# Low-half splitting of the next batch's input shared between VectorE and GpSimd, and a per-tile, three-engine final LayerNorm for the last token group of the MLP

A Trainium2 kernel in raw Bass, reviewed for correctness before it was run.

## The reference

~~~python
import numpy as np
import jax
import jax.numpy as jnp
def _softmax(x, axis=-1):
    return jax.nn.softmax(x, axis=axis)
def _gelu(x):
    return jax.nn.gelu(x, approximate=True)
def _silu(x):
    return jax.nn.silu(x)
def _sigmoid(x):
    return jax.nn.sigmoid(x)
def _layernorm(x, axis=-1, eps=1e-05):
    m = jnp.mean(x, axis=axis, keepdims=True)
    v = jnp.var(x, axis=axis, keepdims=True)
    return (x - m) / jnp.sqrt(v + eps)
def _scatter_add(tgt, idx, src, axis=0):
    return tgt.at[idx].add(src)
def _segment_sum(src, seg, n):
    return jax.ops.segment_sum(src, seg, n)
kernel_name = 'mk_seq_postln_d1_jaxref_r4_e3a5a5'
def setup_inputs(seed: int=0):
    np.random.seed(seed)
    _w = jnp.asarray
    def _L0_attn_setup():
        import jax, jax.numpy as jnp
        import numpy as np
        import math
        HIDDEN = 1024
        N_HEADS = 32
        N_KV_HEADS = 8
        HEAD_DIM = HIDDEN // N_HEADS
        GROUPS = N_HEADS // N_KV_HEADS
        ROPE_THETA = 10000.0
        TOKEN_BUDGET = 128
        INIT_BUDGET = 128
        RECENT_BUDGET = 128
        CHUNK = 16
        B, S = (1, 512)
        def _rotate_half(x):
            x1, x2 = jnp.split(x, 2, axis=-1)
            return jnp.concatenate([-x2, x1], axis=-1)
        def _rope(seq_len, dtype):
            inv_freq = 1.0 / ROPE_THETA ** (jnp.arange(0, HEAD_DIM, 2, dtype=jnp.float32) / HEAD_DIM)
            freqs = jnp.arange(seq_len, dtype=jnp.float32)[:, None] * inv_freq[None, :]
            emb = jnp.concatenate([freqs, freqs], axis=-1)
            return (jnp.cos(emb).astype(dtype), jnp.sin(emb).astype(dtype))
        key = jax.random.key(seed)
        ks = jax.random.split(key, 5)
        sc = 0.02
        return {'hidden_states': jax.random.normal(ks[0], (B, S, HIDDEN), dtype=jnp.float32), 'wq': jax.random.normal(ks[1], (N_HEADS * HEAD_DIM, HIDDEN), dtype=jnp.float32) * sc, 'wk': jax.random.normal(ks[2], (N_KV_HEADS * HEAD_DIM, HIDDEN), dtype=jnp.float32) * sc, 'wv': jax.random.normal(ks[3], (N_KV_HEADS * HEAD_DIM, HIDDEN), dtype=jnp.float32) * sc, 'wo': jax.random.normal(ks[4], (HIDDEN, N_HEADS * HEAD_DIM), dtype=jnp.float32) * sc}
    _L0_attn_in = _L0_attn_setup()
    def _L0_ffn_setup():
        import jax, jax.numpy as jnp
        import numpy as np
        GROUP_SIZE = 128
        def dequantize(imatrix, scales, zeros, group_size, out_dtype):
            rs = jnp.repeat(scales, group_size, axis=0)
            rz = jnp.repeat(zeros, group_size, axis=0)
            return ((imatrix.astype(rs.dtype) - rz.astype(rs.dtype)) * rs).astype(out_dtype)
        key = jax.random.key(seed)
        ks = jax.random.split(key, 10)
        H, I, G = (1024, 3584, GROUP_SIZE)
        B, S = (4, 512)
        x = jax.random.normal(ks[0], (B, S, H), dtype=jnp.float32)
        gate_w = jax.random.randint(ks[1], (H, I), 0, 16, dtype=jnp.int32)
        gate_z = jax.random.randint(ks[2], (H // G, I), 0, 16, dtype=jnp.int32)
        gate_s = jax.random.uniform(ks[3], (H // G, I), dtype=jnp.float32) * 0.01
        up_w = jax.random.randint(ks[4], (H, I), 0, 16, dtype=jnp.int32)
        up_z = jax.random.randint(ks[5], (H // G, I), 0, 16, dtype=jnp.int32)
        up_s = jax.random.uniform(ks[6], (H // G, I), dtype=jnp.float32) * 0.01
        down_w = jax.random.randint(ks[7], (I, H), 0, 16, dtype=jnp.int32)
        down_z = jax.random.randint(ks[8], (I // G, H), 0, 16, dtype=jnp.int32)
        down_s = jax.random.uniform(ks[9], (I // G, H), dtype=jnp.float32) * 0.01
        return {'x': x, 'gate_w': gate_w, 'gate_z': gate_z, 'gate_s': gate_s, 'up_w': up_w, 'up_z': up_z, 'up_s': up_s, 'down_w': down_w, 'down_z': down_z, 'down_s': down_s}
    _L0_ffn_in = _L0_ffn_setup()
    _d = {'L0_attn_hidden_states': _L0_attn_in['hidden_states'], 'L0_attn_wq': _L0_attn_in['wq'], 'L0_attn_wk': _L0_attn_in['wk'], 'L0_attn_wv': _L0_attn_in['wv'], 'L0_attn_wo': _L0_attn_in['wo'], 'L0_ffn_gate_w': _L0_ffn_in['gate_w'], 'L0_ffn_gate_z': _L0_ffn_in['gate_z'], 'L0_ffn_gate_s': _L0_ffn_in['gate_s'], 'L0_ffn_up_w': _L0_ffn_in['up_w'], 'L0_ffn_up_z': _L0_ffn_in['up_z'], 'L0_ffn_up_s': _L0_ffn_in['up_s'], 'L0_ffn_down_w': _L0_ffn_in['down_w'], 'L0_ffn_down_z': _L0_ffn_in['down_z'], 'L0_ffn_down_s': _L0_ffn_in['down_s']}
    _x0 = _d['L0_attn_hidden_states']
    _d['L0_attn_hidden_states'] = jax.random.normal(jax.random.fold_in(jax.random.key(seed), 1), (4, 512, 1024), dtype=_x0.dtype)
    del _x0
    return _d
def reference(L0_attn_hidden_states, L0_attn_wq, L0_attn_wk, L0_attn_wv, L0_attn_wo, L0_ffn_gate_w, L0_ffn_gate_z, L0_ffn_gate_s, L0_ffn_up_w, L0_ffn_up_z, L0_ffn_up_s, L0_ffn_down_w, L0_ffn_down_z, L0_ffn_down_s):
    def _L0_attn_ref(hidden_states, wq, wk, wv, wo):
        import jax, jax.numpy as jnp
        import numpy as np
        import math
        HIDDEN = 1024
        N_HEADS = 32
        N_KV_HEADS = 8
        HEAD_DIM = HIDDEN // N_HEADS
        GROUPS = N_HEADS // N_KV_HEADS
        ROPE_THETA = 10000.0
        TOKEN_BUDGET = 128
        INIT_BUDGET = 128
        RECENT_BUDGET = 128
        CHUNK = 16
        B, S = (1, 512)
        def _rotate_half(x):
            x1, x2 = jnp.split(x, 2, axis=-1)
            return jnp.concatenate([-x2, x1], axis=-1)
        def _rope(seq_len, dtype):
            inv_freq = 1.0 / ROPE_THETA ** (jnp.arange(0, HEAD_DIM, 2, dtype=jnp.float32) / HEAD_DIM)
            freqs = jnp.arange(seq_len, dtype=jnp.float32)[:, None] * inv_freq[None, :]
            emb = jnp.concatenate([freqs, freqs], axis=-1)
            return (jnp.cos(emb).astype(dtype), jnp.sin(emb).astype(dtype))
        b, s, _ = hidden_states.shape
        dtype = hidden_states.dtype
        NEG = jnp.finfo(dtype).min
        q = (hidden_states @ wq.T).reshape(b, s, N_HEADS, HEAD_DIM).transpose(0, 2, 1, 3)
        k = (hidden_states @ wk.T).reshape(b, s, N_KV_HEADS, HEAD_DIM).transpose(0, 2, 1, 3)
        v = (hidden_states @ wv.T).reshape(b, s, N_KV_HEADS, HEAD_DIM).transpose(0, 2, 1, 3)
        cos, sin = _rope(s, dtype)
        q = q * cos[None, None] + _rotate_half(q) * sin[None, None]
        k = k * cos[None, None] + _rotate_half(k) * sin[None, None]
        k = jnp.repeat(k, GROUPS, axis=1)
        v = jnp.repeat(v, GROUPS, axis=1)
        scores = jnp.einsum('bhqd,bhkd->bhqk', q, k) / math.sqrt(HEAD_DIM)
        q_pos = jnp.arange(s)[:, None]
        k_pos = jnp.arange(s)[None, :]
        causal = k_pos <= q_pos
        masked = jnp.where(causal[None, None], scores, NEG)
        pad = -s % CHUNK
        padded = jnp.pad(masked, ((0, 0), (0, 0), (0, 0), (0, pad)), constant_values=NEG)
        n_chunks = (s + pad) // CHUNK
        chunk_max = padded.reshape(b, N_HEADS, s, n_chunks, CHUNK).max(axis=-1)
        k_top = min(max(3, TOKEN_BUDGET // CHUNK), n_chunks)
        _, topk_idx = jax.lax.top_k(chunk_max, k_top)
        chunk_mask = jnp.any(topk_idx[..., None] == jnp.arange(n_chunks), axis=-2)
        tok_mask = jnp.repeat(chunk_mask, CHUNK, axis=-1)[..., :s]
        init_mask = k_pos < INIT_BUDGET
        recent_mask = k_pos > q_pos - RECENT_BUDGET
        allowed = causal[None, None] & (tok_mask | init_mask[None, None] | recent_mask[None, None])
        final = jnp.where(allowed, scores, NEG)
        attn = jax.nn.softmax(final, axis=-1)
        out = jnp.einsum('bhqk,bhkd->bhqd', attn, v)
        out = out.transpose(0, 2, 1, 3).reshape(b, s, N_HEADS * HEAD_DIM)
        return out @ wo.T
    def _L0_ffn_ref(x, gate_w, gate_z, gate_s, up_w, up_z, up_s, down_w, down_z, down_s):
        import jax, jax.numpy as jnp
        import numpy as np
        GROUP_SIZE = 128
        def dequantize(imatrix, scales, zeros, group_size, out_dtype):
            rs = jnp.repeat(scales, group_size, axis=0)
            rz = jnp.repeat(zeros, group_size, axis=0)
            return ((imatrix.astype(rs.dtype) - rz.astype(rs.dtype)) * rs).astype(out_dtype)
        dt = x.dtype
        gate_proj = dequantize(gate_w, gate_s, gate_z, GROUP_SIZE, dt)
        up_proj = dequantize(up_w, up_s, up_z, GROUP_SIZE, dt)
        down_proj = dequantize(down_w, down_s, down_z, GROUP_SIZE, dt)
        gate = jax.nn.silu(jnp.dot(x, gate_proj))
        up = jnp.dot(x, up_proj)
        return jnp.dot(gate * up, down_proj)
    x = L0_attn_hidden_states
    x = _layernorm(x + _L0_attn_ref(x, L0_attn_wq, L0_attn_wk, L0_attn_wv, L0_attn_wo), axis=-1)
    x = _layernorm(x + _L0_ffn_ref(x, L0_ffn_gate_w, L0_ffn_gate_z, L0_ffn_gate_s, L0_ffn_up_w, L0_ffn_up_z, L0_ffn_up_s, L0_ffn_down_w, L0_ffn_down_z, L0_ffn_down_s), axis=-1)
    return x
_drawn_inputs = setup_inputs
def setup_inputs(seed=0):
    import zlib
    import numpy as np
    out = dict(_drawn_inputs(seed))
    spreads = {}
    factors = {}
    for name, (base, spread) in spreads.items():
        noise = np.random.default_rng([zlib.crc32(name.encode()), seed]).standard_normal(out[name].shape)
        drawn = base * np.exp(spread * noise) if base else spread * noise
        out[name] = jnp.asarray(drawn.astype(out[name].dtype))
    for name, factor in factors.items():
        out[name] = (out[name] * factor).astype(out[name].dtype)
    return out
~~~

## The kernel before

This version passed the check below.

Parts that the change does not touch are left out, as marked.

~~~python
from contextlib import ExitStack
import numpy as np
import concourse.bass as bass
from concourse import mybir
F32 = mybir.dt.float32
F16 = mybir.dt.float16
I32 = mybir.dt.int32
ALU = mybir.AluOpType
ACT = mybir.ActivationFunctionType
AX = mybir.AxisListType
P = 128
BATCH, SEQ, HID = 4, 512, 1024
TOK = BATCH * SEQ
HEADS, KV_HEADS = 32, 8
HD = HID // HEADS
PER_KV = HEADS // KV_HEADS
KV = KV_HEADS * HD
QKV = HID + 2 * KV
KT = HID // P
SEQ_TILES = SEQ // P
CHUNK = 16
BLOCK_CHUNKS = P // CHUNK
N_CHUNKS = SEQ // CHUNK
TOP = 8
INNER = 3584
IC = 256
MLP_CHUNKS = INNER // IC
UNITS = 12
UW = 512
EPS = 1e-5
W_SCALE = 256.0
X1_SCALE = 16.0
MASKED = -30000.0
TAKEN = 3.0e38
TAKEN_OVER = 1.0e38
PARTS = ((0, 0), (0, 1), (1, 0))
X_CREDIT = 8
PROJ_READ_CREDIT = 2
S_CREDIT = 3
ST_CREDIT = 37
EXP_CREDIT = 2
ONE = 1
EDGE_CREDIT = 2
W_SLOTS = 3
STAGE_DMAS = 12
STAGE_COUNT = 16 * STAGE_DMAS
RAW_SLOTS = 2
FIRST_SLOTS = 4
SCALED_CREDIT = 2
def hold(eng, passed):
    eng.sem_inc(passed, 1)
def host_constants():
# ... lines 53 to 57 left out
    cos = np.tile(np.cos(both) * unscale, (PER_KV, 1))
    sin = np.tile(np.sin(both) * sign * unscale, (PER_KV, 1))
# ... lines 60 to 77 left out
class ChunkWeights:
    def __init__(self, nc, space, semaphore, w_units, z_units, s_units):
# ... lines 80 to 98 left out
        self.unit_in = [semaphore(f"unit_in{i}") for i in range(FIRST_SLOTS)]
        self.spread_done = semaphore("spread_done")
        self.centred = semaphore("centred")
        self.scaled = semaphore("scaled")
        self.hi_done = semaphore("hi_done")
        self.lo_done = semaphore("lo_done")
        self.passed = semaphore("unit_passed")
# ... lines 106 to 125 left out
    def spread(self, pool, c, k):
        self.wait_loaded(pool, c, k)
        pool.wait_ge(self.scaled, c * UNITS + k + 1)
        hold(pool, self.passed)
        self.nc.gpsimd.partition_broadcast(self.z_all[:, k % 2, :], self.row(c, k, 0).bitcast(I32), channels=P).then_inc(self.spread_done, 1)
        self.nc.gpsimd.partition_broadcast(self.s_all[:, k % 2, :], self.row(c, k, 1), channels=P).then_inc(self.spread_done, 1)
    def scale(self, dve, c, k):
        raw = self.staged(c, k)
        w = raw.bitcast(F32)
        dve.wait_ge(self.spread_done, c * (2 * UNITS) + 2 * k + 2)
        self.wait_loaded(dve, c, k)
        self.nc.vector.tensor_tensor(w, raw, self.z_all[:, k % 2, :], ALU.subtract).then_inc(self.centred, 1)
        dve.wait_ge(self.centred, c * UNITS + k + 1)
        self.nc.vector.scalar_tensor_tensor(out=w, in0=w, scalar=W_SCALE, in1=self.s_all[:, k % 2, :], op0=ALU.mult,
                                            op1=ALU.mult).then_inc(self.scaled, 1)
    def high(self, act, c, s, k):
        act.wait_ge(self.scaled, c * UNITS + k + 1 + SCALED_CREDIT)
        self.nc.scalar.activation(self.sets[s][0][:, k, :], self.staged(c, k).bitcast(F32), ACT.Copy).then_inc(self.hi_done, 1)
    def low(self, dve, c, s, k):
        dve.wait_ge(self.hi_done, c * UNITS + k + 1)
        self.nc.vector.tensor_tensor(self.sets[s][1][:, k, :], self.staged(c, k).bitcast(F32), self.sets[s][0][:, k, :],
                                     ALU.subtract).then_inc(self.lo_done, 1)
def attention(nc, xT, x, wqkvT, woT, rotary, const16, const32, x1, shared, units):
    with ExitStack() as ctx:
        sb = lambda name, shape, dt: ctx.enter_context(nc.sbuf_tensor(name, shape, dt))
        sem = lambda name: ctx.enter_context(nc.semaphore(name))
# ... lines 152 to 188 left out
        bank = [ctx.enter_context(nc.psum_tensor(f"bank{i}", [P, 512], F32)) for i in range(8)]
# ... lines 190 to 238 left out
        BODY_QUERIES = KV_HEADS - 3
        PROJ = HEAD + BODY_QUERIES + 2 * SEQ_TILES
        ROPES = 10
        QUERY_ROPE = (1, 2, 4, 5, 6, 7, 8, 9)
        HEAD_ROPE = {K0: 0, Q0: 1, Q1: 2, K1: 3, Q2: 4}
# ... lines 244 to 247 left out
        FIRST_HEAD = (K0, V0, V0 + 1, V0 + 2, V0 + 3, Q0, Q1, K1, Q2)
        FIRST_BANK = (0, 1, 2, 3, 4, 5, 6, 7, 5)
        def head_bank(i):
            return bank[5] if i < V0 or i % 2 == 1 else bank[3]
        UNITS_SPREAD = {KV_HEADS - 2: (0, 1), KV_HEADS - 1: (2, 3)}
        UNITS_BEFORE = 4
        def output_bank(n):
            return bank[5] if n % 2 == 0 else bank[3]
        BESIDE_OUTPUT = {0: (0, 1, 2), 2: (3, 4, 5), 3: (6, 7, 8), 5: (9, 10)}
        S_UNITS = [(0, range(4)), (1, range(2)), (1, range(2, 4))] + [(i, range(j, j + 1)) for i in (2, 3) for j in range(4)]
        GROUP_S = len(S_UNITS)
        ROW_UNITS = [sum(1 for i, _ in S_UNITS if i <= row) for row in range(SEQ_TILES)]
        PIECES = (((0, 0),), ((0, 1), (384, 3)), ((0, 2),))
        PIECE_AT, PIECE_N = (0, 512, 1024), (512, 512, 256)
        KEY_AT = (0, 512, 1024, 512 + 384)
        GROUP_ST = PER_KV * len(PIECES)
        def w_place(u):
# ... lines 265 to 267 left out
            return W_SLOTS + u % 2, 0, y[:, u % 2, :]
        def x_tile(kt):
            return xin[:, kt, :] if kt < 4 else y[:, (kt - 4) // 2, (kt % 2) * SEQ:(kt % 2 + 1) * SEQ]
        block = ctx.enter_context(nc.Block())
        @block.sync
        def _(sp):
            def load_x(b):
                sp.wait_ge(x_lo, b * KT + KT)
                hold(sp, passed)
                for kt in range(KT):
                    sp.dma_start(x_tile(kt), xT[b, kt * P:(kt + 1) * P, :]).then_inc(x_loaded[kt], 16)
            def send(b, n, query, keys, first=False):
                s = n % 2
# ... lines 281 to 291 left out
            def load_w(u):
# ... lines 293 to 295 left out
                elif u >= W_SLOTS:
                    sp.wait_ge(x_lo, KT + X_CREDIT)
                kt = u % KT
                src = wqkvT[kt * P:(kt + 1) * P, :] if u < KT else woT[kt * P:(kt + 1) * P, :]
                sp.dma_start(to, src).then_inc(w_loaded[s], 16)
            for kt in range(KT):
                sp.dma_start(x_tile(kt), xT[0, kt * P:(kt + 1) * P, :]).then_inc(x_loaded[kt], 16)
                load_w(kt)
            sp.dma_start(c16[:, :], const16).then_inc(const_in, 16)
# ... lines 305 to 325 left out
            def batch(b, more):
# ... lines 327 to 333 left out
                if more:
                    sp.wait_ge(x_lo, (b + 1) * KT + KT + X_CREDIT)
                    hold(sp, passed)
                for s in range(2):
# ... lines 338 to 363 left out
        def _(pool):
# ... lines 365 to 369 left out
            for s in range(2):
                pool.sem_inc(stage_sent[s], STAGE_COUNT)
                pool.sem_inc(y_stored[s], 16)
            nc.gpsimd.memset(power[:, :], -0.5).then_inc(pool_set, 1)
            nc.gpsimd.memset(ones[:, :], 1.0).then_inc(pool_set, 1)
            nc.gpsimd.memset(zero[:, :], 0.0).then_inc(pool_set, 1)
            nc.gpsimd.memset(bias[:, :, :, :], 0.0).then_inc(pool_set, 1)
            pool.wait_ge(pool_set, 4)
            pool.wait_ge(const_in, 48)
            def rotate(b, n, tile):
                pool.wait_ge(proj_read, tile + 1 + PROJ_READ_CREDIT)
                nc.gpsimd.tensor_tensor(r_sin[:, :], r_sin[:, :], rot[:, 1, :], ALU.mult).then_inc(sin_done, 1)
                pool.wait_ge(sin_done, b * ROPES + n + 1)
                nc.gpsimd.tensor_tensor(r_out[:, :], r_cos[:, :], r_sin[:, :], ALU.add).then_inc(rotated, 1)
                pool.wait_ge(rot_hi, b * ROPES + n + 1)
                nc.gpsimd.tensor_tensor(stage[:, n % 2, 1, :], r_out[:, :], stage[:, n % 2, 0, :], ALU.subtract).then_inc(stage_full, 1)
            def edges(b, g, i):
                pool.wait_ge(edge_ready, b * (2 * KV_HEADS) + 2 * g + i - 1)
                pool.wait_ge(st_done, b * (KV_HEADS * GROUP_ST) + (g - 1) * GROUP_ST + ST_CREDIT)
                nc.gpsimd.tensor_tensor(edge_diag[:, g % 2, i - 2, :, :], ident.unsqueeze(1).broadcast_to([P, PER_KV, P]),
                                        edge[:, i % 2, :].unsqueeze(2).broadcast_to([P, PER_KV, P]), ALU.mult).then_inc(edge_done, 1)
            for i in (K0, Q0, Q1, K1, Q2):
                rotate(0, HEAD_ROPE[i], FIRST_HEAD.index(i))
            for i in (2, 3):
                edges(0, 0, i)
            def batch(b, more):
                def low(g):
                    pool.wait_ge(o_done, b * KV_HEADS + g + 1)
                    nc.gpsimd.tensor_tensor(ot[1][:, g, :], o_norm[:, :], ot[0][:, g, :], ALU.subtract).then_inc(ot_done, 1)
                def spread(ks):
                    for k in ks:
                        units.spread(pool, 0, k)
                    pool.wait_ge(units.spread_done, 2 * ks[-1] + 2)
                def norm_power(t):
                    s = t % 2
                    pool.wait_ge(var_done, b * SEQ_TILES + t + 1)
                    nc.gpsimd.tensor_tensor(rstd[:, s:s + 1], var_eps[:, s:s + 1], power[:, :], ALU.pow).then_inc(rstd_done, 1)
                for g in range(KV_HEADS):
                    if g:
                        low(g - 1)
                    if g + 1 < KV_HEADS:
                        for i in (2, 3):
                            edges(b, g + 1, i)
                    if g < BODY_QUERIES:
                        rotate(b, QUERY_ROPE[g + 3], body_tiles(b) + g)
                    elif more:
                        i = (K0, Q0, Q1)[g - BODY_QUERIES]
                        rotate(b + 1, HEAD_ROPE[i], next_head(b) + i)
                    elif g >= KV_HEADS - 2:
                        pool.wait_ge(edge_done, (b + 1) * (2 * KV_HEADS) + EDGE_CREDIT)
                        pool.wait_ge(ot_done, b * KV_HEADS + g + ONE)
# ... lines 421 to 428 left out
                for t in range(SEQ_TILES):
                    norm_power(t)
                    if not more and t < 2:
                        pool.wait_ge(rstd_done, b * SEQ_TILES + t + 1)
                        spread((8 + 2 * t, 9 + 2 * t))
                    if more and t < 2:
                        edges(b + 1, 0, t + 2)
            batches(pool, batch)
        @block.scalar
        def _(act):
            def split_x(b, tiles=range(KT)):
                for kt in tiles:
                    act.wait_ge(x_loaded[kt], b * 16 + 16)
                    nc.scalar.activation(xs[0][:, kt, :], x_tile(kt), ACT.Copy).then_inc(x_hi, 1)
            act.sem_inc(exp_done, EXP_CREDIT)
            def high_w(u):
                s, use, w32 = w_place(u)
                act.wait_ge(w_loaded[s], 16 * (use + 1))
                nc.scalar.activation((wqkv[0] if u < KT else wo[0])[:, u % KT, :], w32, ACT.Copy, scale=W_SCALE).then_inc(w_hi, 1)
            for kt in range(KT):
                split_x(0, [kt])
                high_w(kt)
            def rotated_hi(b, n):
                act.wait_ge(rotated, b * ROPES + n + 1)
                act.wait_ge(stage_sent[n % 2], b * (ROPES // 2 * STAGE_COUNT) + (n // 2 + 1) * STAGE_COUNT)
                nc.scalar.activation(stage[:, n % 2, 0, :], r_out[:, :], ACT.Copy).then_inc(rot_hi, 1)
            rotated_hi(0, HEAD_ROPE[K0])
# ... lines 456 to 463 left out
            def batch(b, more):
                for g in range(KV_HEADS):
                    slot = g % 4
                    act.wait_ge(bias_turned, b * (2 * KV_HEADS) + 2 * g + 1 + ONE)
                    nc.scalar.activation(q_stack[96:128, slot, 0:2, :], bias_t[0][96:128, :].rearrange("p (j n) -> p j n", j=2),
                                         ACT.Copy).then_inc(bias_in_a, 1)
                    act.wait_ge(pv_done, b * KV_HEADS + g + ONE)
                    for j in range(PER_KV):
                        for k in range(len(PIECES)):
                            u = j * len(PIECES) + k
                            act.wait_ge(st_done, b * (KV_HEADS * GROUP_ST) + g * GROUP_ST + u + 1 + ST_CREDIT)
                            nc.scalar.activation(probs[:, j, PIECE_AT[k]:PIECE_AT[k] + PIECE_N[k]], st_bank[u % 2][:, 0:PIECE_N[k]],
                                                 ACT.Exp, scale=float(HD) ** -0.5).then_inc(exp_done, 1)
                        if not more and g == KV_HEADS - 1:
                            for k in ((), (0,), (1,), (2,))[j]:
# ... lines 479 to 483 left out
                    if more and g == BODY_QUERIES - 1:
                        act.wait_ge(proj_done, next_head(b))
                        split_x(b + 1)
                if more:
# ... lines 488 to 494 left out
        def _(pe):
            def product(out, lhs, rhs, n):
# ... lines 497 to 499 left out
                return [lambda i=i: one(i) for i in range(n)]
            def proj_room(tile, back):
                pe.wait_ge(proj_read, tile - back + 1 + PROJ_READ_CREDIT)
            def column_tile(to, c):
                return product(to[:, :], lambda a, kt: wqkv[a][:, kt, c * P:(c + 1) * P], lambda a, kt: xs[a][:, kt, :], 3 * KT)
# ... lines 505 to 510 left out
            def scores(b, g, u):
                i, heads = S_UNITS[u]
                pe.wait_ge(s_read, b * (KV_HEADS * GROUP_S) + g * GROUP_S + u + (S_CREDIT if g == 0 and u == 0 else 1))
                n, out = P * (i + 1), s_bank[(g * GROUP_S + u) % 3]
                for k, j in enumerate(heads):
# ... lines 516 to 520 left out
            def begin_scores(b, g):
                for n in ((0, 1) if g == 0 else (QUERY_ROPE[g],)):
                    pe.wait_ge(stage_sent[n % 2], b * (ROPES // 2 * STAGE_COUNT) + (n // 2 + 2) * STAGE_COUNT)
            def run(passes, tile, back, beside=(), every=4, b=None):
                beside = list(beside)
                proj_room(tile, back)
# ... lines 527 to 533 left out
            for kt in range(KT):
                pe.wait_ge(x_lo, kt + 1 + X_CREDIT)
                pe.wait_ge(w_lo, kt + 1)
                for passes in tiles[:Q2]:
# ... lines 538 to 548 left out
            def batch(b, more):
# ... lines 550 to 576 left out
                for g in range(KV_HEADS):
# ... lines 578 to 620 left out
                    if project and g:
                        if more and g == BODY_QUERIES:
                            pe.wait_ge(x_lo, (b + 1) * KT + KT + X_CREDIT)
                        proj_room(tile, 1)
                    for u in range(GROUP_ST):
# ... lines 626 to 655 left out
                        run(head_tile(i, head_bank(i)), next_head(b) + i, 1 if i == K1 else 2)
                    begin_scores(b + 1, 0)
                pe.wait_ge(ot_done, b * KV_HEADS + KV_HEADS + ONE)
                for passes in early:
                    for f in passes[3 * KT - 3:]:
                        last = f()
                    last.then_inc(proj_done, 1)
                for n in range(len(early), 2 * SEQ_TILES):
                    run(output_passes(n), outputs + n, 1 if n == 0 else 2, BESIDE_OUTPUT.get(n, ()) if more else (), 6, b + 1)
            batches(pe, batch)
        @block.vector
        def _(dve):
            def split_x(b, tiles=range(KT)):
                for kt in tiles:
                    dve.wait_ge(x_hi, b * KT + kt + 1)
                    nc.vector.tensor_tensor(xs[1][:, kt, :], x_tile(kt), xs[0][:, kt, :], ALU.subtract).then_inc(x_lo, 1)
            dve.sem_inc(x_lo, X_CREDIT)
            dve.sem_inc(units.lo_done, FIRST_SLOTS)
            dve.sem_inc(units.scaled, SCALED_CREDIT)
            def low_w(u):
                kt, w16, w32 = u % KT, wqkv if u < KT else wo, w_place(u)[2]
                dve.wait_ge(w_hi, u + 1)
                nc.vector.scalar_tensor_tensor(out=w16[1][:, kt, :], in0=w32, scalar=W_SCALE, in1=w16[0][:, kt, :],
                                               op0=ALU.mult, op1=ALU.subtract).then_inc(w_lo, 1)
            dve.sem_inc(proj_read, PROJ_READ_CREDIT)
            dve.sem_inc(s_read, S_CREDIT)
            dve.sem_inc(o_read, ONE)
            for kt in range(KT):
                split_x(0, [kt])
                low_w(kt)
            dve.wait_ge(const_in, 48)
# ... lines 687 to 694 left out
            def rotate(b, n, number, from_bank):
# ... lines 696 to 699 left out
                nc.vector.tensor_tensor(r_cos[:, :], tile, rot[:, 0, :], ALU.mult)
                nc.vector.stream_shuffle(out=r_sin[:, :], in_=tile, mask=[(i + HD // 2) % HD for i in range(HD)]).then_inc(proj_read, 1)
            def rows_of(i):
                return i % 2, BLOCK_CHUNKS * (i + 1)
# ... lines 704 to 737 left out
            def bias_rows(b, g, i, step_before):
                s, n = rows_of(i)
                stepped(step_before)
                if i >= 2:
                    dve.wait_ge(edge_done, b * (2 * KV_HEADS) + 2 * g + i - 1 - 2 + EDGE_CREDIT)
                    nc.vector.tensor_reduce(edge[:, s, :], pen_edge[:, s, :, :], AX.X, ALU.add).then_inc(edge_ready, 1)
                    source = pen[:, s, :, 0:n]
                else:
# ... lines 746 to 748 left out
                nc.vector.tensor_tensor(bias[:, i, :, 0:n], source, top8[:, s, :, 0:1].broadcast_to([P, PER_KV, n]),
                                        ALU.subtract).then_inc(bias_done, 1)
            def row_tile(b, g, i):
                reduce_rows(b, g, i)
# ... lines 753 to 756 left out
            def normalise(b, g):
# ... lines 758 to 767 left out
                dve.wait_ge(ot_done, b * KV_HEADS + g + ONE)
                nc.vector.tensor_tensor(o_norm[:, :], o_bank[:, :], row_inv[:, :], ALU.mult).then_inc(o_read, 1)
                yield
                dve.wait_ge(o_read, b * KV_HEADS + g + 1 + ONE)
# ... lines 772 to 798 left out
            assert steps[0] == DVE_GROUP_STEPS, steps
            def batch(b, more):
                steps[0], steps[1] = 0, b * DVE_STEPS + DVE_GROUP_STEPS
                for g in range(KV_HEADS):
                    ahead = g + 1 < KV_HEADS
                    divide = normalise(b, g - 1) if g else iter(())
                    if ahead:
                        reduce_rows(b, g + 1, 0)
                        top0 = find_top(b, g + 1, 0)
                    dve.wait_ge(bias_turned, b * (2 * KV_HEADS) + 2 * g + 2 + ONE)
                    nc.vector.tensor_copy(q_stack[96:128, g % 4, 2:4, :], bias_t[1][96:128, :].rearrange("p (j n) -> p j n", j=2)).then_inc(bias_in_d, 1)
                    if more and g == BODY_QUERIES:
                        split_x(b + 1)
                    if ahead:
                        reduce_rows(b, g + 1, 1)
                        bias_rows(b, g + 1, 0, top0)
                        top1 = find_top(b, g + 1, 1)
                        next(divide, None)
                        bias_rows(b, g + 1, 1, top1)
                        next(divide, None)
                        reduce_rows(b, g + 1, 2)
                        next(divide, None)
                        top2 = find_top(b, g + 1, 2)
                        next(divide, None)
                        reduce_rows(b, g + 1, 3)
# ... lines 824 to 854 left out
                def add_residual(t):
                    s = t % 2
                    dve.wait_ge(y_loaded[s], b * 32 + 16 * (t // 2 + 1))
                    for h in range(2):
# ... lines 859 to 861 left out
                        nc.vector.scalar_tensor_tensor(out=half, in0=output_bank(n)[:, :], scalar=1.0 / (W_SCALE * W_SCALE), in1=half,
                                                       op0=ALU.mult, op1=ALU.add).then_inc(proj_read, 1)
                        dve.wait_ge(proj_read, outputs + n + 1 + PROJ_READ_CREDIT)
                        last = step(nc.vector.bn_stats(stats[:, s, h, :], half))
# ... lines 866 to 868 left out
                    stepped(last)
                    nc.vector.tensor_scalar(var_eps[:, s:s + 1], mean_var[:, s, 1:2], EPS, None, ALU.add).then_inc(var_done, 1)
                def norm(t):
                    s = t % 2
                    dve.wait_ge(rstd_done, b * SEQ_TILES + t + 1)
                    nc.vector.tensor_scalar(y[:, s, :], y[:, s, :], mean_var[:, s, 0:1], rstd[:, s:s + 1], ALU.subtract,
                                            ALU.mult).then_inc(y_done, 1)
                if more:
                    row_tile(b + 1, 0, 0)
# ... lines 878 to 899 left out
DVE_GROUP_STEPS = 4 * 1 + 2 * 2
DVE_STEPS = KV_HEADS * DVE_GROUP_STEPS + KV_HEADS * 3 + SEQ_TILES * 3
def mlp(nc, x1, units, ident32, out):
    with ExitStack() as ctx:
        sb = lambda name, shape, dt: ctx.enter_context(nc.sbuf_tensor(name, shape, dt))
        sem = lambda name: ctx.enter_context(nc.semaphore(name))
        TILES = TOK // P
        TT = TOK // 512
        x1s = [sb(f"x1s{p}", [P, KT, TOK], F16) for p in range(2)]
        acc = sb("acc", [P, TILES, HID], F32)
        units.sets[1] = [sb(f"second_set{p}", [P, UNITS, UW], F16) for p in range(2)]
        silu = units.spare
        hidden = sb("hidden", [P, 2, 512], F32)
        hs = [units.spare_halves[0:2], [units.spare_halves[2], sb("hs11", [P, 2, 512], F16)]]
        ident = sb("ident", [P, P], F32)
        stats = sb("stats2", [P, 4, 2, 6], F32)
        mean_var = sb("mean_var2", [P, 4, 2], F32)
        var_eps = sb("var_eps2", [P, 4], F32)
        rstd = sb("rstd2", [P, 4], F32)
        power = sb("power2", [P, 4], F32)
        bank = [ctx.enter_context(nc.psum_tensor(f"mbank{i}", [P, 512], F32)) for i in range(8)]
        gate_bank, up_bank, down_bank = bank[0:4:2], bank[1:4:2], bank[4:8]
        ident_in = sem("ident_in")
        acc_in = [sem(f"acc_in{k}") for k in range(4 + TT - 1)]
        turned = sem("turned")
        turned_hi = sem("turned_hi")
        turned_read = sem("turned_read")
        gu_done = sem("gu_done")
        silu_done = sem("silu_done")
        glu_done = sem("glu_done")
        h_hi = sem("h_hi")
        h_lo = sem("h_lo")
        down_done = sem("down_done")
        acc_done = sem("acc_done")
        stats_done = sem("stats_done")
        var_done = sem("var_done2")
        rstd_done = sem("rstd_done2")
        out_done = sem("out_done")
        stored = sem("stored")
        power_set = sem("power_set")
        DOWN_CREDIT = 33
        TILE_DOWNS = 8
        CHUNK_DOWNS = TT * TILE_DOWNS
        GLUS = 2 * TT
        PAIRS = MLP_CHUNKS // 2
        x1_rows = x1.rearrange("b (t p) h -> p (b t) h", p=P)
        out_rows = out.rearrange("b (t p) h -> p (b t) h", p=P)
        def pairs(eng, body):
            body(0, 0, True)
            body(1, 1, True)
            with eng.Fori(1, PAIRS - 1) as i:
# ... lines 951 to 954 left out
        TURNS = 8
        TURN_AFTER = {("glu", 0): 1, ("down", 0): 2, ("down", 1): 3}
        ORDER = (("glu", 0), ("glu", 1), ("down", 0), ("glu", 2), ("down", 1), ("glu", 3), ("down", 2), ("down", 3))
        BEHIND = {("glu", 0): (0, 1), ("glu", 1): (2, 3), ("down", 0): (4,), ("glu", 2): (5, 6), ("down", 1): (7,),
# ... lines 959 to 961 left out
        def _(sp):
            sp.dma_start(ident[:, :], ident32).then_inc(ident_in, 16)
            for t in range(4):
                sp.dma_start(acc[:, t, :], x1_rows[:, t, :]).then_inc(acc_in[t], 16)
            for k in range(UNITS):
                units.load(sp, 1, k)
                if k in (1, 3, 4):
                    tt = (1, 3, 4).index(k) + 1
                    sp.dma_start(acc[:, 4 * tt:4 * tt + 4, :], x1_rows[:, 4 * tt:4 * tt + 4, :]).then_inc(acc_in[3 + tt], 16)
            with sp.Fori(2, MLP_CHUNKS) as c:
                for k in range(UNITS):
                    units.load(sp, c, k)
            for t in range(TILES):
                sp.wait_ge(out_done, t + 1)
                sp.dma_start(out_rows[:, t, :], acc[:, t, :]).then_inc(stored, 16)
            sp.wait_ge(stored, 16 * TILES)
        @block.gpsimd
        def _(pool):
            pool.sem_inc(down_done, DOWN_CREDIT)
            nc.gpsimd.memset(power[:, :], -0.5).then_inc(power_set, 1)
            with pool.Fori(1, MLP_CHUNKS) as c:
                for k in range(UNITS):
                    units.spread(pool, c, k)
            pool.wait_ge(power_set, 1)
            for k in range(TT):
                pool.wait_ge(var_done, k + 1)
                nc.gpsimd.tensor_tensor(rstd[:, :], var_eps[:, :], power[:, :], ALU.pow).then_inc(rstd_done, 1)
        @block.scalar
        def _(act):
            act.sem_inc(glu_done, 2)
            def unit_high(c, s, k):
                if k == 0:
                    act.wait_ge(down_done, c * CHUNK_DOWNS + 1)
                units.high(act, c, s, k)
            def turn(tt, k):
                t, h = 4 * tt + k // 2, k % 2
                act.wait_ge(turned, tt * TURNS + k + 1)
                nc.scalar.activation(x1s[0][:, 4 * h:4 * h + 4, t * P:(t + 1) * P], down_bank[k % 4][:, :].rearrange("p (k t) -> p k t", k=4),
                                     ACT.Copy, scale=X1_SCALE).then_inc(turned_hi, 1)
            for k in range(TURNS):
                turn(0, k)
            def chunk(c, s, more):
                for kind, tt in ORDER:
                    behind = BEHIND[kind, tt] if more else ()
                    if kind == "glu":
                        for j in range(2):
                            n = 2 * tt + j
                            act.wait_ge(gu_done, c * GLUS + n + 1)
                            act.wait_ge(glu_done, c * GLUS + n + 1)
                            nc.scalar.activation(silu[:, j, :], gate_bank[j][:, :], ACT.Silu, scale=1.0 / (W_SCALE * X1_SCALE)).then_inc(silu_done, 1)
                            act.wait_ge(glu_done, c * GLUS + n + 1 + 2)
                            act.wait_ge(down_done, c * CHUNK_DOWNS + TILE_DOWNS * (tt - 1) + DOWN_CREDIT)
                            nc.scalar.activation(hs[0][tt % 2][:, j, :], hidden[:, j, :], ACT.Copy).then_inc(h_hi, 1)
                            if behind:
                                unit_high(c + 1, 1 - s, behind[j])
                    elif behind:
                        unit_high(c + 1, 1 - s, behind[0])
                    if isinstance(c, int) and c == 0 and (kind, tt) in TURN_AFTER:
                        for k in range(TURNS):
                            turn(TURN_AFTER[kind, tt], k)
            pairs(act, chunk)
        @block.tensor
        def _(pe):
            pe.wait_ge(ident_in, 16)
            def turn(tt):
                if tt:
                    pe.wait_ge(acc_in[3 + tt], 16)
                if tt >= 2:
                    pe.wait_ge(acc_done, TILE_DOWNS * (tt - 1) + 4)
                for k in range(TURNS):
                    t, h = 4 * tt + k // 2, k % 2
                    if tt == 0 and h == 0:
                        pe.wait_ge(acc_in[t], 16)
                    if tt * TURNS + k >= 4:
                        pe.wait_ge(turned_read, tt * TURNS + k - 3)
                    for q in range(4):
                        last = nc.tensor.transpose(down_bank[k % 4][:, q * P:(q + 1) * P], acc[:, t, (4 * h + q) * P:(4 * h + q + 1) * P], ident[:, :])
                    last.then_inc(turned, 1)
            turn(0)
            def chunk(c, s, more):
                first = isinstance(c, int) and c == 0
                for kind, tt in ORDER:
# ... lines 1044 to 1057 left out
                    else:
                        if tt == 0:
                            pe.wait_ge(units.lo_done, c * UNITS + UNITS + FIRST_SLOTS)
                        if first:
                            pe.wait_ge(turned_read, min(tt + 2, TT) * TURNS)
                        pe.wait_ge(h_lo, c * GLUS + 2 * tt + 2)
                        for m in range(TILE_DOWNS):
                            tl, h = divmod(m, 2)
                            pe.wait_ge(acc_done, c * CHUNK_DOWNS + TILE_DOWNS * tt + m + 1)
                            for i in range(6):
                                j, (a, w) = i // 3, PARTS[i % 3]
# ... lines 1069 to 1075 left out
        def _(dve):
            dve.sem_inc(acc_done, 4)
            def turn(tt, k):
                t, h = 4 * tt + k // 2, k % 2
                dve.wait_ge(turned_hi, tt * TURNS + k + 1)
                nc.vector.scalar_tensor_tensor(out=x1s[1][:, 4 * h:4 * h + 4, t * P:(t + 1) * P],
                                               in0=down_bank[k % 4][:, :].rearrange("p (k t) -> p k t", k=4), scalar=X1_SCALE,
                                               in1=x1s[0][:, 4 * h:4 * h + 4, t * P:(t + 1) * P], op0=ALU.mult,
                                               op1=ALU.subtract).then_inc(turned_read, 1)
            for k in range(TURNS):
                turn(0, k)
            def chunk(c, s, more):
                for kind, tt in ORDER:
                    behind = BEHIND[kind, tt] if more else ()
                    if kind == "glu":
                        for j in range(2):
                            n = 2 * tt + j
                            dve.wait_ge(silu_done, c * GLUS + n + 1)
                            nc.vector.scalar_tensor_tensor(out=hidden[:, j, :], in0=up_bank[j][:, :], scalar=1.0 / (W_SCALE * X1_SCALE),
                                                           in1=silu[:, j, :], op0=ALU.mult, op1=ALU.mult).then_inc(glu_done, 1)
                            if behind:
                                units.scale(dve, c + 1, behind[j])
                            dve.wait_ge(h_hi, c * GLUS + n + 1)
                            nc.vector.tensor_tensor(hs[1][tt % 2][:, j, :], hidden[:, j, :], hs[0][tt % 2][:, j, :],
                                                    ALU.subtract).then_inc(h_lo, 1)
                            if behind:
                                units.low(dve, c + 1, 1 - s, behind[j])
                    else:
                        for m in range(TILE_DOWNS):
                            tl, h = divmod(m, 2)
                            part = acc[:, 4 * tt + tl, 512 * h:512 * (h + 1)]
                            dve.wait_ge(down_done, c * CHUNK_DOWNS + TILE_DOWNS * tt + m + 1 + DOWN_CREDIT)
                            nc.vector.scalar_tensor_tensor(out=part, in0=down_bank[m % 4][:, :], scalar=1.0 / W_SCALE, in1=part,
                                                           op0=ALU.mult, op1=ALU.add).then_inc(acc_done, 1)
                            if behind and m == 2:
                                units.scale(dve, c + 1, behind[0])
                            if behind and m == 5:
                                units.low(dve, c + 1, 1 - s, behind[0])
                        if not more:
                            norm(c, tt)
                    if isinstance(c, int) and c == 0 and (kind, tt) in TURN_AFTER:
                        for k in range(TURNS):
                            turn(TURN_AFTER[kind, tt], k)
            def norm(c, tt):
                dve.wait_ge(acc_done, c * CHUNK_DOWNS + TILE_DOWNS * (tt + 1) + 4)
                for t in range(4):
                    for h in range(2):
                        nc.vector.bn_stats(stats[:, t, h, :], acc[:, 4 * tt + t, 512 * h:512 * (h + 1)]).then_inc(stats_done, 1)
                dve.wait_ge(stats_done, 16 * tt + 8)
                for t in range(4):
                    nc.vector.bn_aggr(mean_var[:, t, :], stats[:, t, :, :].rearrange("p a b -> p (a b)")).then_inc(stats_done, 2)
                dve.wait_ge(stats_done, 16 * tt + 16)
                nc.vector.tensor_scalar(var_eps[:, :], mean_var[:, :, 1], EPS, None, ALU.add).then_inc(var_done, 1)
                dve.wait_ge(rstd_done, tt + 1)
                for t in range(4):
                    nc.vector.tensor_scalar(acc[:, 4 * tt + t, :], acc[:, 4 * tt + t, :], mean_var[:, t, 0:1], rstd[:, t:t + 1],
                                            ALU.subtract, ALU.mult).then_inc(out_done, 1)
            pairs(dve, chunk)
def transformer_layer(nc, d_in, x1, out):
    with ExitStack() as ctx:
        shared = ctx.enter_context(nc.sbuf_tensor("shared", [P, 2 * KT * QKV], F16))
        units = ChunkWeights(nc, shared, lambda name: ctx.enter_context(nc.semaphore(name)), d_in["w_units"], d_in["z_units"],
                             d_in["s_units"])
        attention(nc, d_in["xT"], d_in["x"], d_in["wqkvT"], d_in["woT"], d_in["rotary"], d_in["const16"], d_in["const32"], x1, shared, units)
        mlp(nc, x1, units, d_in["ident32"], out)
_OUT = ((BATCH, SEQ, HID), "float32")
def kernel(**inputs):
    import concourse.bacc as _bacc
    from concourse.bass_utils import run_bass_kernel_spmd as _run
    arr = {k: np.asarray(a) for k, a in inputs.items()}
    x = arr["L0_attn_hidden_states"]
# ... lines 1147 to 1172 left out
    d_in = {k: nc.dram_tensor(k, a.shape, mybir.dt.from_np(a.dtype), kind="ExternalInput").ap() for k, a in arrays.items()}
    out = nc.dram_tensor("out", _OUT[0], F32, kind="ExternalOutput").ap()
    x1 = nc.dram_tensor("x1", _OUT[0], F32, kind="Internal").ap()
# ... lines 1176 to 1179 left out
~~~

## The change

For batches after the first, the low fp16 halves of x are now computed by two engines. VectorE keeps the even tiles, GpSimd takes the odd ones, and both count into `x_lo`. In the MLP tail, the last group of four token tiles is no longer normalised as a block. Each tile's statistics follow its last accumulation, GpSimd takes the power, VectorE forms `-mean * rstd`, and ScalarE applies scale and shift in place, so the four stores start earlier.

~~~diff
--- before.py
+++ after.py
@@ -404,8 +404,12 @@
                     s = t % 2
                     pool.wait_ge(var_done, b * SEQ_TILES + t + 1)
                     nc.gpsimd.tensor_tensor(rstd[:, s:s + 1], var_eps[:, s:s + 1], power[:, :], ALU.pow).then_inc(rstd_done, 1)
                 for g in range(KV_HEADS):
+                    if more and g == BODY_QUERIES:
+                        for kt in range(1, KT, 2):
+                            pool.wait_ge(x_hi, (b + 1) * KT + kt + 1)
+                            nc.gpsimd.tensor_tensor(xs[1][:, kt, :], x_tile(kt), xs[0][:, kt, :], ALU.subtract).then_inc(x_lo, 1)
                     if g:
                         low(g - 1)
                     if g + 1 < KV_HEADS:
                         for i in (2, 3):
@@ -664,9 +668,9 @@
                     run(output_passes(n), outputs + n, 1 if n == 0 else 2, BESIDE_OUTPUT.get(n, ()) if more else (), 6, b + 1)
             batches(pe, batch)
         @block.vector
         def _(dve):
-            def split_x(b, tiles=range(KT)):
+            def split_x(b, tiles):
                 for kt in tiles:
                     dve.wait_ge(x_hi, b * KT + kt + 1)
                     nc.vector.tensor_tensor(xs[1][:, kt, :], x_tile(kt), xs[0][:, kt, :], ALU.subtract).then_inc(x_lo, 1)
             dve.sem_inc(x_lo, X_CREDIT)
@@ -807,9 +811,9 @@
                         top0 = find_top(b, g + 1, 0)
                     dve.wait_ge(bias_turned, b * (2 * KV_HEADS) + 2 * g + 2 + ONE)
                     nc.vector.tensor_copy(q_stack[96:128, g % 4, 2:4, :], bias_t[1][96:128, :].rearrange("p (j n) -> p j n", j=2)).then_inc(bias_in_d, 1)
                     if more and g == BODY_QUERIES:
-                        split_x(b + 1)
+                        split_x(b + 1, range(0, KT, 2))
                     if ahead:
                         reduce_rows(b, g + 1, 1)
                         bias_rows(b, g + 1, 0, top0)
                         top1 = find_top(b, g + 1, 1)
@@ -916,8 +920,9 @@
         mean_var = sb("mean_var2", [P, 4, 2], F32)
         var_eps = sb("var_eps2", [P, 4], F32)
         rstd = sb("rstd2", [P, 4], F32)
         power = sb("power2", [P, 4], F32)
+        shift = sb("shift", [P, 4], F32)
         bank = [ctx.enter_context(nc.psum_tensor(f"mbank{i}", [P, 512], F32)) for i in range(8)]
         gate_bank, up_bank, down_bank = bank[0:4:2], bank[1:4:2], bank[4:8]
         ident_in = sem("ident_in")
         acc_in = [sem(f"acc_in{k}") for k in range(4 + TT - 1)]
@@ -934,8 +939,10 @@
         stats_done = sem("stats_done")
         var_done = sem("var_done2")
         rstd_done = sem("rstd_done2")
         out_done = sem("out_done")
+        shift_done = sem("shift_done")
+        last_done = sem("last_done")
         stored = sem("stored")
         power_set = sem("power_set")
         DOWN_CREDIT = 33
         TILE_DOWNS = 8
@@ -971,9 +978,12 @@
             with sp.Fori(2, MLP_CHUNKS) as c:
                 for k in range(UNITS):
                     units.load(sp, c, k)
             for t in range(TILES):
-                sp.wait_ge(out_done, t + 1)
+                if t < TILES - 4:
+                    sp.wait_ge(out_done, t + 1)
+                else:
+                    sp.wait_ge(last_done, t - (TILES - 4) + 1)
                 sp.dma_start(out_rows[:, t, :], acc[:, t, :]).then_inc(stored, 16)
             sp.wait_ge(stored, 16 * TILES)
         @block.gpsimd
         def _(pool):
@@ -982,11 +992,14 @@
             with pool.Fori(1, MLP_CHUNKS) as c:
                 for k in range(UNITS):
                     units.spread(pool, c, k)
             pool.wait_ge(power_set, 1)
-            for k in range(TT):
+            for k in range(TT - 1):
                 pool.wait_ge(var_done, k + 1)
                 nc.gpsimd.tensor_tensor(rstd[:, :], var_eps[:, :], power[:, :], ALU.pow).then_inc(rstd_done, 1)
+            for t in range(4):
+                pool.wait_ge(var_done, TT + t)
+                nc.gpsimd.tensor_tensor(rstd[:, t:t + 1], var_eps[:, t:t + 1], power[:, t:t + 1], ALU.pow).then_inc(rstd_done, 1)
         @block.scalar
         def _(act):
             act.sem_inc(glu_done, 2)
             def unit_high(c, s, k):
@@ -1019,8 +1032,12 @@
                     if isinstance(c, int) and c == 0 and (kind, tt) in TURN_AFTER:
                         for k in range(TURNS):
                             turn(TURN_AFTER[kind, tt], k)
             pairs(act, chunk)
+            for t in range(4):
+                act.wait_ge(shift_done, t + 1)
+                tile = acc[:, TILES - 4 + t, :]
+                nc.scalar.activation(tile, tile, ACT.Identity, bias=shift[:, t:t + 1], scale=rstd[:, t:t + 1]).then_inc(last_done, 1)
         @block.tensor
         def _(pe):
             pe.wait_ge(ident_in, 16)
             def turn(tt):
@@ -1106,17 +1123,34 @@
                             part = acc[:, 4 * tt + tl, 512 * h:512 * (h + 1)]
                             dve.wait_ge(down_done, c * CHUNK_DOWNS + TILE_DOWNS * tt + m + 1 + DOWN_CREDIT)
                             nc.vector.scalar_tensor_tensor(out=part, in0=down_bank[m % 4][:, :], scalar=1.0 / W_SCALE, in1=part,
                                                            op0=ALU.mult, op1=ALU.add).then_inc(acc_done, 1)
+                            if not more and tt == TT - 1 and h == 1:
+                                last_statistics(c, tl)
+                                if tl:
+                                    last_shift(tl - 1)
                             if behind and m == 2:
                                 units.scale(dve, c + 1, behind[0])
                             if behind and m == 5:
                                 units.low(dve, c + 1, 1 - s, behind[0])
-                        if not more:
+                        if not more and tt < TT - 1:
                             norm(c, tt)
                     if isinstance(c, int) and c == 0 and (kind, tt) in TURN_AFTER:
                         for k in range(TURNS):
                             turn(TURN_AFTER[kind, tt], k)
+            def last_statistics(c, t):
+                dve.wait_ge(acc_done, c * CHUNK_DOWNS + TILE_DOWNS * (TT - 1) + 2 * t + 2 + 4)
+                for h in range(2):
+                    nc.vector.bn_stats(stats[:, t, h, :], acc[:, TILES - 4 + t, 512 * h:512 * (h + 1)]).then_inc(stats_done, 1)
+                done = 16 * (TT - 1) + 3 * t
+                dve.wait_ge(stats_done, done + 2)
+                nc.vector.bn_aggr(mean_var[:, t, :], stats[:, t, :, :].rearrange("p a b -> p (a b)")).then_inc(stats_done, 1)
+                dve.wait_ge(stats_done, done + 3)
+                nc.vector.tensor_scalar(var_eps[:, t:t + 1], mean_var[:, t, 1:2], EPS, None, ALU.add).then_inc(var_done, 1)
+            def last_shift(t):
+                dve.wait_ge(rstd_done, TT + t)
+                nc.vector.scalar_tensor_tensor(out=shift[:, t:t + 1], in0=mean_var[:, t, 0:1], scalar=-1.0, in1=rstd[:, t:t + 1],
+                                               op0=ALU.mult, op1=ALU.mult).then_inc(shift_done, 1)
             def norm(c, tt):
                 dve.wait_ge(acc_done, c * CHUNK_DOWNS + TILE_DOWNS * (tt + 1) + 4)
                 for t in range(4):
                     for h in range(2):
@@ -1130,8 +1164,9 @@
                 for t in range(4):
                     nc.vector.tensor_scalar(acc[:, 4 * tt + t, :], acc[:, 4 * tt + t, :], mean_var[:, t, 0:1], rstd[:, t:t + 1],
                                             ALU.subtract, ALU.mult).then_inc(out_done, 1)
             pairs(dve, chunk)
+            last_shift(3)
 def transformer_layer(nc, d_in, x1, out):
     with ExitStack() as ctx:
         shared = ctx.enter_context(nc.sbuf_tensor("shared", [P, 2 * KT * QKV], F16))
         units = ChunkWeights(nc, shared, lambda name: ctx.enter_context(nc.semaphore(name)), d_in["w_units"], d_in["z_units"],
~~~

## The check

The check is the build for the chip, then a run in the instruction-level simulator with its race detector on. The run must end, and the outputs must be finite and agree with the reference within bounds. The ways it can end:

A. it passes
B. a data race: two accesses to the same memory (SBUF, PSUM or DRAM) that nothing orders, a PSUM bank conflict among them
C. a semaphore race: a wait that different increments can meet, or an increment or clear that is not ordered with a wait and can change what the wait sees
D. deadlock or hang: instructions wait on each other for ever, whether the build finds the cycle, the simulator stops, or the run times out
E. NaN or inf turns up in an output or on the way
F. wrong values: finite, but they differ from the reference by more than the check allows
G. a read of memory that was never written or still holds another tile's data, or an access out of bounds
H. the build refuses the kernel: no space, an operand or instruction that the hardware rules do not allow, or a check of the builder such as low-precision accumulation
I. the chip stops the program with an error

## The review, before the run

**`x_lo` with two producers.**
- Each later batch adds 4 increments from VectorE and 4 from GpSimd, so the total stays 8.
- The visible waits on later batches ask for full totals: `pe.wait_ge(x_lo, (b + 1) * KT + KT + X_CREDIT)`, the same value on SP, and `sp.wait_ge(x_lo, b * KT + KT)` in `load_x`. No mixture of the two engines can meet them early.
- The partial waits `kt + 1 + X_CREDIT` belong to batch 0, which VectorE still splits alone.
- Increments of one batch cannot run into the next. They need `x_hi`, then `x_loaded`, then `load_x`, which waits for the whole previous count. PE's wait also comes before the `proj_done` value that ScalarE needs for the next split.

**Data of the split.**
- GpSimd waits `x_hi >= (b + 1) * KT + kt + 1`, the value VectorE would use, and ScalarE increments in `kt` order.
- `xs[1]` was last read by PE for batch b. ScalarE passes `act.wait_ge(proj_done, next_head(b))` before its first new `x_hi`, so GpSimd's writes are ordered transitively.
- Later overwrites of `xin`, `y` and `xs[0]` follow the full `x_lo` count, directly or through PE, so they cover GpSimd's reads.
- The fp32 minus fp16 into fp16 form on GpSimd already exists in `rotate`.

**Deadlock at g = 5.** This is the place that deserves the least trust, because GpSimd now blocks on ScalarE before `low(4)`.
- ScalarE's split stands at the end of its g = 4. It needs the group 4 exponentials, the body projections and the x loads.
- GpSimd has by then finished `low(3)`, `edges(b, 5, ·)` and `rotate` of body tile 4.
- `low(4)` needs `o_done` of group 4, which comes after those exponentials, so the exponentials cannot depend on it.
- `normalise(b, 4)` waits `ot_done` for `low(3)` only.
- SP's `load_x` must already precede the sends of the next head, since the earlier version needed the same x before that projection. Sends of g ≤ 4 depend on GpSimd work before the new code.
- VectorE's steps before its own half of the split need nothing from GpSimd at g ≥ 5. No cycle was found.

**MLP counts, with TT = 4.**
- `var_done`: 3 from `norm`, then one per tile. GpSimd waits `TT + t` = 4..7, which matches 3 + (t + 1).
- `rstd_done`: 3 plus one per tile. `last_shift(t)` waits 4 + t, correct.
- `stats_done`: `norm` adds 8 + 4·2 = 16 per group, 48 in all. Then 2 + 1 per tile gives `done + 2` and `done + 3` with `done = 48 + 3t`.
- `acc_done`: after m = 2t + 1 the count is 4 + 32c + 24 + 2t + 2, exactly the wait in `last_statistics`.
- `last_shift` runs for tiles 0, 1 and 2 inside the loop and for 3 after `pairs`. Four `shift_done` meet four ScalarE waits.
- `out_done` reaches 12 for stores 0..11, and `last_done` reaches 4 for 12..15.

**MLP data.**
- ScalarE writes `acc[:, TILES - 4 + t, :]` after `shift_done`. VectorE gives that only after waiting for the accumulations, the `bn_stats` and GpSimd's `rstd`, so the acc and rstd hazards are ordered transitively.
- SP stores after `last_done`.
- GpSimd overwrites `rstd` column 0 only after `var_done` = 4, issued on VectorE behind `norm(2)`'s reads. The old code reused `rstd` in the same way.
- VectorE rewrites `var_eps` after `norm(2)` waited `rstd_done >= 3`.
- Concurrent accesses to `shift`, `rstd` and `var_eps` touch different columns.

**Operands, space, numerics.**
- The Trainium skill's page on ScalarE allows `[128,1]` scale and bias pointers and lists identity in every table set.
- `rstd * x + (-mean * rstd)` in fp32 equals the old normalisation up to rounding.
- `shift` costs 16 bytes per partition. The large MLP tensors and `shared` come to about 207 KiB of roughly 208 KiB usable. It fits, though closely.
- Two more semaphores are no visible strain.

The remaining doubt is in lines not shown: another `x_lo` wait, or a different position of SP's loads.

Chances: A 85%, B 4%, C 3%, D 4%, E 0.5%, F 1%, G 0.5%, H 1.5%, I 0.5%.

Forecast: A.

## The result

The version passed the check.

## An earlier try

An earlier version of this change deadlocked:

~~~text
DeadlockException: Deadlock detected!
simulate(): machine quiescent with 8 timeline(s) still parked — deadlock:
  core 0 I-15101: parked on DeviceAcquire { device: Engine { engine: Pool, component: WAIT_STAGE }, role: OTHER, parts: DeviceParts { mask: 65535, mode: 0 } }
  core 0 I-1581: parked on SemWait { wait: SyncWait { sync_type: semaphore, id: 146, ant_name: Some("st_done"), wait_mode: sem_ge_reg, wait_value: None, wait_reg: Some("Activation_tmp_1578") }, receive_overhead_ns: 8 }
  core 0 I-1583: parked on DeviceAcquire { device: Engine { engine: Activation, component: WAIT_STAGE }, role: OTHER, parts: DeviceParts { mask: 65535, mode: 0 } }
  core 0 I-337: parked on SemWait { wait: SyncWait { sync_type: semaphore, id: 128, ant_name: Some("x_lo"), wait_mode: sem_ge_reg, wait_value: None, wait_reg: Some("SP_tmp_334") }, receive_overhead_ns: 0 }
  core 0 I-3562: parked on SemWait { wait: SyncWait { sync_type: semaphore, id: 128, ant_name: Some("x_lo"), wait_mode: sem_ge_reg, wait_value: None, wait_reg: Some("PE_tmp_3558") }, receive_overhead_ns: 12 }
[cut]
~~~

From that version to this one:

~~~diff
--- before.py
+++ after.py
@@ -399,24 +399,24 @@
                 def spread(ks):
                     for k in ks:
                         units.spread(pool, 0, k)
                     pool.wait_ge(units.spread_done, 2 * ks[-1] + 2)
                 def norm_power(t):
                     s = t % 2
                     pool.wait_ge(var_done, b * SEQ_TILES + t + 1)
                     nc.gpsimd.tensor_tensor(rstd[:, s:s + 1], var_eps[:, s:s + 1], power[:, :], ALU.pow).then_inc(rstd_done, 1)
                 for g in range(KV_HEADS):
-                    if g:
-                        low(g - 1)
                     if more and g == BODY_QUERIES:
                         for kt in range(1, KT, 2):
                             pool.wait_ge(x_hi, (b + 1) * KT + kt + 1)
                             nc.gpsimd.tensor_tensor(xs[1][:, kt, :], x_tile(kt), xs[0][:, kt, :], ALU.subtract).then_inc(x_lo, 1)
+                    if g:
+                        low(g - 1)
                     if g + 1 < KV_HEADS:
                         for i in (2, 3):
                             edges(b, g + 1, i)
                     if g < BODY_QUERIES:
                         rotate(b, QUERY_ROPE[g + 3], body_tiles(b) + g)
                     elif more:
                         i = (K0, Q0, Q1)[g - BODY_QUERIES]
                         rotate(b + 1, HEAD_ROPE[i], next_head(b) + i)
                     elif g >= KV_HEADS - 2:
~~~

## Which parts matter

Each of these was run through the same check:

- the change without its part at lines 986 to 1023 (from `for k in range(TT):`) of the kernel before: failed with a data race ("RaceCondition: Single-core race (core 0) / WRITE(var_eps2) without proper synchronization with prior op READ(var_eps2) which is Pool instruction #618, but this WRITE is only synchronized with Pool instructions through #617. / Prior Instruction I-8857 :  PL TensorTensor wait:S[var_done2]>=4 out=[dt.float32@rstd2_set:[[4, 128], [1, 4]]] in=[dt.float32@var_eps2_set:[[4, 128], [1, 4]], dt.float32@power2_set:[[4, 128], [1, 4]]] op=AluOpType.pow  update:S[rstd_done2]++1")

## Why

**Where GpSimd's share of the split stands.** An earlier try decides this place. Its only difference was that, at `g == BODY_QUERIES`, `low(g - 1)` stood before the odd tiles.

- GpSimd, in code order: `low(4)` with `pool.wait_ge(o_done, b * KV_HEADS + g + 1)`, then the four odd-tile `x_lo` increments.
- TensorE, in code order: `pe.wait_ge(x_lo, (b + 1) * KT + KT + X_CREDIT)`, then `for u in range(GROUP_ST)`.

The message shows PE and SP parked on `x_lo` and Activation parked on `st_done`. With `low(4)` first, GpSimd waits for `o_done` while holding back 4 of the 8 increments. PE waits for all 8 while holding back the work behind its wait.

Part of the link from PE to `o_done` is visible on VectorE. `normalise(b, g - 1)` is a generator, so none of it runs before the first `next(divide, None)`. The later `next(divide, None)` calls stand after `reduce_rows(b, g + 1, 2)` and `reduce_rows(b, g + 1, 3)` in the same trip.

The lines that increment `o_done`, and those that place PE's next scores, are left out. GpSimd's exact wait is not in the part of the message shown. That last link is therefore inferred.

In the passing version the odd tiles come first. The only wait in front of them in that trip is on `x_hi`, which ScalarE produces at the end of its `g == BODY_QUERIES - 1` trip, before its next group. `low(4)` then runs after GpSimd's increments.

**Counting into `x_lo`.** Each later batch still adds 8, as 4 + 4. For b = 0, PE's wait is 8 + 8 + 8 = 24: credit 8, first batch 8, second batch 8. The visible later waits ask for full totals, so the order in which the two engines add does not matter. A partial wait on a later batch could be met by either engine's increments (not run).

**`var_eps` and `rstd` by column.** The run without the part at lines 986 to 1023 raced on `var_eps2`. GpSimd's `pow` behind `var_done2>=4` then reads all four columns.

VectorE runs `last_statistics(c, 1)` before `last_shift(0)`. It writes column 1 before it has waited for that `pow` through `rstd_done`.

In the full change the same `pow` reads `var_eps[:, t:t + 1]`, column 0 only, so the write to column 1 is disjoint. The block-wide `pow` of group 2 is finished before any rewrite, because `norm` waits `rstd_done, tt + 1` = 3.

**Tail counts.**
- `var_done` and `rstd_done` go 3, then 4 to 7. `pool.wait_ge(var_done, TT + t)` and `dve.wait_ge(rstd_done, TT + t)` ask for 4 to 7.
- `stats_done` is 48 after three groups, then 3 per tile, matching `done + 2` and `done + 3`.
- `out_done` ends at 12 and `last_done` at 4. Had SP kept `out_done` for every tile, it would have waited for 13 for ever (not run).

**`acc` in place.** `last_statistics` waits for both halves' `acc_done`, reads them, and issues `var_done`. GpSimd's `rstd` follows, then VectorE's `shift_done`, and only then does ScalarE overwrite the tile. SP stores it after `last_done`.

**Numerics.** `rstd * x + (-mean * rstd)` is the old expression rearranged in fp32. The check accepted the values.

**Not settled.** No run shows the attention change without the MLP change, or the reverse. Nothing shows how much slack the new GpSimd order has, or whether the change gains time.

## On a chip

The pass says nothing about speed. By the Trainium skill's page on SBUF, a VectorE operation with two SBUF inputs contends with a GpSimd operation that reads SBUF, and the later one to issue blocks until the first finishes, so the gain of sharing the split is open on a chip. No chip run is shown.

## The review in hindsight

The forecast was right. The review named the deadlock at g = 5 as the place of least trust, and the earlier try deadlocked in just that area.

One step of its argument was that `low(4)` "needs `o_done` of group 4, which comes after those exponentials, so the exponentials cannot depend on it", which does not turn on where the split stands. The review also read the order of the split and `low(g - 1)` from the diff and found what GpSimd needs before its increments.

It did not say that this order was essential. Asking what would happen with `low(4)` first leads to PE's full `x_lo` wait ahead of its `GROUP_ST` loop, and to VectorE's later `next(divide, None)` calls, behind `reduce_rows(b, g + 1, 2)` and `reduce_rows(b, g + 1, 3)`.

In the MLP tail, "touch different columns" was the fact that mattered. The run with a part left out raced on `var_eps2` when GpSimd's read covered all columns. The review gave it one line and did not point out that column 1 is written before `last_shift(0)` waits.

The space figure of about 207 KiB covers the visible tensors. Any buffers of `ChunkWeights` outside `shared` are not printed, so the sum alone did not show that everything fits; the build that passed does.

## What to carry to other kernels

When part of a semaphore's increments moves to another in-order engine, list every wait that engine passes first, and check that none of them depends on work behind a consumer waiting for the full count. Swapping two blocks on one engine was here the difference between a deadlock and a pass. When a block-wide step becomes per-column, check every reader as well: a read of the whole buffer can race with the next column's write unless it is narrowed or something orders the two.
